# A change to a kernel

A Trainium2 kernel in raw Bass. Each change is traced through the code before it is run; then its result is given, and at the end why.

## The inputs

The reference program's inputs, by name, type and shape:

~~~text
x: float32 [16, 128, 256]
ctx_2048: float32 [16, 128, 256]
pos_BxS2: int32 [16, 128]
itok_BxS_4096_4607: int32 [16, 128]
L0_attn_wq: float32 [256, 256]
L0_attn_bq: float32 [256]
L0_attn_wk: float32 [256, 256]
L0_attn_bk: float32 [256]
L0_attn_wv: float32 [256, 256]
L0_attn_bv: float32 [256]
L0_attn_wo: float32 [256, 256]
L0_attn_bo: float32 [256]
L0_xattn_ssm_kernel: float32 [16, 256]
L0_xattn_D: float32 [16]
L0_ffn_gate_w: float32 [8, 256]
L0_ffn_w13: float32 [8, 512, 256]
L0_ffn_w2: float32 [8, 256, 256]
L0_ffn_sw1: float32 [256, 256]
L0_ffn_sw2: float32 [256, 256]
L0_ffn_sw3: float32 [256, 256]
L0_ffn_expert_bias: float32 [8]
L1_attn_Wq: float32 [256, 256]
L1_attn_Wk: float32 [256, 256]
L1_attn_Wv: float32 [256, 256]
L1_attn_Wo: float32 [256, 256]
L1_xattn_Wq: float32 [2048, 256]
L1_xattn_Wk: float32 [512, 256]
L1_xattn_Wv: float32 [512, 256]
L1_xattn_Wo: float32 [256, 2048]
L1_xattn_q_norm_w: float32 [128]
L1_xattn_k_norm_w: float32 [128]
L1_ffn_gate_w: float32 [16, 256]
L1_ffn_expert_gate_up: float32 [16, 352, 256]
L1_ffn_expert_down: float32 [16, 256, 176]
L1_ffn_shared_gate_up: float32 [1408, 256]
L1_ffn_shared_down: float32 [256, 704]
L1_ffn_shared_gate_vec: float32 [1, 256]
~~~

## The kernel

This version passes the check below. Parts that the changes do not touch are left out, as marked.

~~~python
from contextlib import ExitStack
import numpy as np
import concourse.bass as bass
from concourse import mybir
F32 = mybir.dt.float32
BF16 = mybir.dt.bfloat16
I32 = mybir.dt.int32
U32 = mybir.dt.uint32
ALU = mybir.AluOpType
ACT = mybir.ActivationFunctionType
AX = mybir.AxisListType
P = 128
NB = 16
D = 256
KC = D // P
NH = 16
LN_EPS = 1e-5
class Chain:
    def __init__(self, eng, sem, per, first=0):
        self.eng, self.sem, self.per, self.first = eng, sem, per, first
    def start(self, rnd):
        self.base, self.n = self.first + rnd * self.per, 0
# ... lines 23 to 29 left out
    def __init__(self, nc, ctx, name, parts, room=None):
        self.sem = ctx.enter_context(nc.semaphore(name + "_loaded"))
# ... lines 32 to 42 left out
class Room:
    def __init__(self, words):
        self.words, self.used = words, 0
    def take(self, shape):
        n = int(np.prod(shape[1:]))
        v = self.words[0:shape[0], self.used:self.used + n]
        self.used += n
        if len(shape) == 3:
            return v.rearrange("p (a b) -> p a b", a=shape[1])
        if len(shape) == 4:
            return v.rearrange("p (a b c) -> p a b c", a=shape[1], b=shape[2])
        return v
# ... lines 55 to 66 left out
def periods(eng, period, first=1, last=2):
# ... lines 68 to 76 left out
def each(eng, body, n=NB):
# ... lines 78 to 82 left out
    def sem(name):
        made.append(nc.alloc_semaphore(prefix + "_" + name))
        return made[-1]
# ... lines 86 to 99 left out
class ZeroRows:
    def __init__(self, nc, ctx, name, dram, rows, n):
        self.sem = ctx.enter_context(nc.semaphore(name + "_zeroed"))
        self.rows, self.n, self.total = rows, n, 16 * n
        self.dram = dram.rearrange("(n p r) d -> n p (r d)", p=P, n=n)
    def fetch(self, eng):
        for i in range(self.n):
            eng.dma_start(self.dram[i], self.rows).then_inc(self.sem, 16)
class Sorted:
# ... lines 109 to 113 left out
        self.base, self.slotf, self.slot = sb("base", [P, E]), sb("slotf", [P, NB, E]), sb("slot", [P, K, NB])
        self.slot_u = sb("slot_u", [P, K, NB], U32)
# ... lines 116 to 137 left out
    def place(self, nc, link, ps_rank, ps_count):
# ... lines 139 to 151 left out
    def experts(self, nc, link, number):
        E, T = self.E, self.T
# ... lines 154 to 162 left out
    link(nc.vector.tensor_reduce(amax, v, AX.X, ALU.max, apply_absolute_value=True))
# ... lines 164 to 173 left out
def attention_stage(nc, g, name, w, biases, causal, to_conv, ahead, mxw=None):
    HD = D // NH
    X, ident = g["X"], g["ident"]
    with ExitStack() as ctx:
        sb = lambda n, s, dt=F32: ctx.enter_context(nc.sbuf_tensor(f"{name}_{n}", s, dt))
        sem = stage_semaphores(nc, ctx, name)
# ... lines 180 to 183 left out
        xs = sb("xs", [P, D])
# ... lines 185 to 192 left out
        sums = [sb(f"sums{u}", [P, NH]) for u in range(2)]
# ... lines 194 to 207 left out
        ps_y = ps_o.rearrange("p a c s -> p a (c s)")
        xs_in = sem("xs_in")
        xT_done, xT_in = sem("xT_done"), sem("xT_in")
# ... lines 211 to 213 left out
        rec_ready, spread_ready, rT_done, rT_in, y_done, y_read = sem("rec_ready"), sem("spread_ready"), sem("rT_done"), sem("rT_in"), sem("y_done"), sem("y_read")
# ... lines 215 to 229 left out
        with nc.Block() as block:
# ... lines 231 to 257 left out
            def _(pe):
# ... lines 259 to 282 left out
                def scores(b):
# ... lines 284 to 289 left out
                    for c in range(KC):
                        for r in range(4):
                            rows = slice(32 * r, 32 * r + 32)
# ... lines 293 to 302 left out
                def values(b, u, c):
                    if c == 0:
                        pe.wait_ge(v_in, b + 1)
                        if to_conv:
                            pe.wait_ge(nT_in, count(b - 1))
                        pe.wait_ge(y_read, b)
                    pe.wait_ge(pT_in, b * PG + 3 + c)
                    for e in range(2):
                        for t in range(4):
                            h = 8 * c + 2 * t + e
                            m = nc.tensor.matmul(ps_o[32 * t:32 * t + 32, 0, c, :], vz[u][:, h, :], probT[:, h, :],
                                                 start=e == 0, stop=e == 1)
                    if c == KC - 1:
                        m.then_inc(pv_done, 1)
# ... lines 317 to 336 left out
                def period(k, u, has):
# ... lines 338 to 364 left out
            def _(act):
# ... lines 366 to 404 left out
                def period(k, u, has):
                    if has(1):
                        x_in(k + 1)
                    if has(-1):
                        probs_in(k - 1, 0)
                        probs_in(k - 1, 1)
                    if has(-3) and to_conv:
                        result_in(k - 3)
                    if has(-1):
                        probs_in(k - 1, 2)
                        probs_in(k - 1, 3)
                    if has(0):
                        exps(k, u, 0)
                        exps(k, u, 1)
                    if has(1):
                        queries(k + 1)
                    if has(-1):
                        sums_in(k - 1)
                    if has(0):
                        exps(k, u, 2)
                        exps(k, u, 3)
# ... lines 426 to 429 left out
            def _(dve):
                dve.wait_ge(w.sem, w.total)
                if causal:
                    nc.vector.tensor_copy(mask[:], g["causal"][:, :].unsqueeze(1).to_broadcast([P, 4, P]))
# ... lines 434 to 506 left out
                def period(k, u, has):
                    quantise = mxw and (not isinstance(k, int) or 2 <= k < NB - 2)
                    if has(-1):
                        reciprocals(k - 1, 1 - u)
                    if has(0):
                        row_max(k)
                    if quantise:
                        weight_scales(k - 2, u)
                    if has(1):
                        keys(k + 1)
                    if has(-1):
                        divide(k - 1)
                    if has(1):
                        values_in(k + 1, 1 - u)
                    if quantise:
                        weights_rounded(k - 2, u)
                    if has(-1):
                        result(k - 1, 1 - u)
# ... lines 525 to 528 left out
            def _(pool):
# ... lines 530 to 541 left out
                def period(k, u, has):
                    quantise = mxw and (not isinstance(k, int) or 2 <= k < NB - 2)
                    if has(-1):
                        spread_reciprocals(k - 1)
                    if quantise:
                        weights_scaled(k - 2, u)
                        weights_out(k - 2, u)
                    if has(-1):
                        pool.wait_ge(ve_ready, k)
                        nc.gpsimd.tensor_tensor(rstd[:, 0:1], ve[:, 0:1], g["mhalf"][:, 0:1], ALU.pow).then_inc(rstd_ready, 1)
                periods(pool, period, *span)
def conv_stage(nc, g, w, th):
    H, I = 16, 8
    N = I * I * NB
    X, ident, QT, xT, gate = g["X"], g["ident"], g["QT"], g["xT"], w["gate"]
    with ExitStack() as ctx:
        sb = lambda n, s, dt=F32: ctx.enter_context(nc.sbuf_tensor(f"conv_{n}", s, dt))
        sem = stage_semaphores(nc, ctx, "conv")
# ... lines 560 to 574 left out
        kv_ready, y_done, y_read, out_ready = sem("kv_ready"), sem("y_done"), sem("y_read"), sem("out_ready")
# ... lines 576 to 579 left out
        with nc.Block() as block:
            @block.gpsimd
            def _(pool):
# ... lines 583 to 593 left out
                def row(b, u):
                    pool.wait_ge(ve_ready, b + 1)
                    pool.wait_ge(x_out, count(b - 1))
                    nc.gpsimd.tensor_tensor(rstd[u][:, 0:1], ve[u][:, 0:1], g["mhalf"][:, 0:1], ALU.pow).then_inc(rstd_ready, 1)
                rounds2(pool, row, nothing)
            @block.tensor
            def _(pe):
                def head_pair(k):
                    h = 2 * k
                    for u in range(2):
# ... lines 604 to 606 left out
                        pe.wait_ge(y_read, count(2 * (h + u) - 2))
# ... lines 608 to 614 left out
                pe.wait_ge(y_read, 2 * H)
# ... lines 616 to 638 left out
            def _(act):
                act.wait_ge(w.sem, w.total)
                def head_pair(k):
                    for u in range(2):
                        h = 2 * k + u
                        act.wait_ge(y_done, count(h - 1))
                        nc.scalar.copy(toep[u][:, 1], toeps[:, bass.ds(h, 1), P:2 * P].rearrange("p a l -> p (a l)")).then_inc(far_ready, 1)
# ... lines 646 to 658 left out
            def _(dve):
# ... lines 660 to 666 left out
                def head_pair(k, ahead=True):
                    for u in range(2):
                        h = 2 * k + u
                        dve.wait_ge(y_done, h + 1)
                        for c in range(KC):
                            q = QT[:, c, bass.ds(h * I, I), :].unsqueeze(2).to_broadcast([P, I, I, NB])
                            dve.wait_ge(out_ready, count(2 * h + c - 1))
                            nc.vector.tensor_tensor(prod[c][:], y[u][:, c], q, ALU.mult).then_inc(y_read, 1)
                        if ahead:
                            diagonal(h + 2, u)
                        for c in range(KC):
                            dve.wait_ge(y_read, 2 * h + c + 1)
                            nc.vector.tensor_reduce(outT[:, c, bass.ds(h * I, I), :], prod[c].rearrange("p i j b -> p j b i"),
                                                    AX.X, ALU.add).then_inc(out_ready, 1)
# ... lines 681 to 684 left out
                def front(b, u):
                    cr.start(b)
                    dve.wait_ge(oT_done, b + 1)
                    nc.vector.tensor_tensor(res[u][:], yT[u], X[:, b, :], ALU.add).then_inc(res_in, 1)
# ... lines 689 to 702 left out
MXTILES = 40
assert MXTILES * P >= NB * P * MXK + MXE * (P - 1) - P + 1
def mx_limits(nc, link, v, amax, least, most):
    link(nc.vector.tensor_reduce(amax, v, AX.X, ALU.max, apply_absolute_value=True))
# ... lines 707 to 716 left out
def sparse_mx_stage(nc, g, w, th, q, w13q, w2q, pos_dram, cos_t, sin_t, zeroed, xbuf, ybuf, ahead):
    E, K, F = MXE, MXK, D
    QROWS, NPAIR = 2, NB // 2
    FIRST, DEPTH = 8, 4
    T, G = 4, MXTILES // 4
    NX = QROWS * K * D // MXBL
    X, ident, ident_b = g["X"], g["ident"], g["ident_b"]
    with ExitStack() as ctx:
        sb = lambda n, s, dt=F32: ctx.enter_context(nc.sbuf_tensor(f"mx_{n}", s, dt))
        bank = [ctx.enter_context(nc.psum_tensor(f"mx_bank{i}", [P, 512], F32)) for i in (0, 1, 4, 5, 6, 7)]
        bank16 = [ctx.enter_context(nc.psum_tensor(f"mx_half{i}", [P, 8, P], BF16)) for i in range(2)]
        sem = stage_semaphores(nc, ctx, "mx")
# ... lines 729 to 735 left out
        expert, slot_u = order.expert, order.slot_u
# ... lines 737 to 743 left out
        xs, xeT, hq, hqT = ([sb(f"{n}{u}", shape, BF16) for u in range(2)] for n, shape in (
            ("xs", [P, T, D]), ("xeT", [P, T, KC, P]), ("hq", [P, T, F]), ("hqT", [P, T, F // P, P])))
        sl = [sb(f"sl{u}", [P, F]) for u in range(T)]
        hv, hm, ysb = ([sb(f"{n}{u}", [P, T, D]) for u in range(2)] for n in ("hv", "hm", "ysb"))
# ... lines 748 to 750 left out
        got = [sb(f"got{i}", [P, K, D]) for i in range(DEPTH)]
# ... lines 752 to 758 left out
        ps_y = [bank[2 + u].rearrange("p (t d) -> p t d", t=2) for u in range(2)]
# ... lines 760 to 763 left out
        xv_ready, xq_ready, dx, scattered = sem("xv_ready"), sem("xq_ready"), sem("dve_x"), sem("scattered")
        up_done, ssilu, sh_ready, sT_done, sT_in, sy_done, acc_ready = (
            sem("up_done"), sem("ssilu"), sem("sh_ready"), sem("sT_done"), sem("sT_in"), sem("sy_done"), sem("acc_ready"))
        xs_in, y_stored = [sem(f"xs_in{u}") for u in range(2)], [sem(f"y_stored{u}") for u in range(2)]
# ... lines 768 to 771 left out
        got_in = [sem(f"got_in{i}") for i in range(DEPTH)]
        sums, ve_ready, rstd_ready, x_out, dback, fence = (
            sem("sums"), sem("ve_ready"), sem("rstd_ready"), sem("x_out"), sem("dve_back"), sem("fence"))
# ... lines 775 to 785 left out
        with nc.Block() as block:
            @block.sync
            def _(sp):
# ... lines 789 to 793 left out
                sp.wait_ge(scattered, 16 * K * NB)
                def period(j, u, has):
                    k = 2 * j + u
                    if has(0):
                        if not isinstance(k, int) or k >= 2:
                            sp.wait_ge(xe_done, k - 1)
                        sp.dma_start(xs[u][:], xbuf[bass.ds(k * T * P, T * P), :].rearrange("(t p) d -> p t d", p=P)).then_inc(xs_in[u], 16)
                    if has(-3):
                        sp.wait_ge(y_in, 2 * (k - 2))
                        sp.dma_start(ybuf[bass.ds((k - 3) * T * P, T * P), :].rearrange("(t p) d -> p t d", p=P),
                                     ysb[1 - u][:]).then_inc(y_stored[1 - u], 16)
                groups(period, sp, 0, 3)
            @block.tensor
            def _(pe):
# ... lines 808 to 840 left out
                def tokens_transposed(k):
                    u = k % 2
                    pe.wait_ge(xs_in[u], 16 * (k // 2) + 16)
# ... lines 844 to 891 left out
                pe.wait_ge(sh_ready, FIRST)
                pe.wait_ge(acc_ready, FIRST)
                all_groups()
                pe.wait_ge(h_ready, MXTILES)
                shared_rows(FIRST, NB)
            @block.scalar
            def _(act):
# ... lines 899 to 922 left out
                def period(j, u, has):
                    k = 2 * j + u
                    if has(1):
                        act.wait_ge(xe_done, k + 2)
                        if has(-1):
                            act.wait_ge(h_done, T * k)
                        nc.scalar.copy(xeT[1 - u].rearrange("p t c s -> p (t c) s"), ps_x[:]).then_inc(xe_in, 1)
                        for t in range(T):
                            act.wait_ge(h_done, T * (k + 1) + t + 1)
                            if has(0):
                                act.wait_ge(h_ready, T * k + t + 1)
                            nc.scalar.activation(sl[t][:], ps_h[t][:, 0:F], ACT.Silu).then_inc(silu_ready, 1)
                    if has(-1):
                        act.wait_ge(qh_done, k)
                        if has(-3):
                            act.wait_ge(y_done, 2 * (k - 2))
                        nc.scalar.copy(hqT[1 - u].rearrange("p t c s -> p (t c) s"), ps_q[:]).then_inc(qh_in, 1)
                        for i in range(2):
                            act.wait_ge(y_done, 2 * (k - 1) + i + 1)
                            if i == 0 and has(-3):
                                act.wait_ge(y_stored[1 - u], 16 * (j + (u - 1) // 2))
                            nc.scalar.copy(ysb[1 - u][:, 2 * i:2 * i + 2, :], ps_y[i]).then_inc(y_in, 1)
# ... lines 945 to 959 left out
            def _(dve):
# ... lines 961 to 992 left out
                order.mark(nc, ch.link, g["iota"], idxf).then_inc(mask_ready, 1)
# ... lines 994 to 999 left out
                nc.vector.tensor_tensor(topn[:], top[:], den[:, :].unsqueeze(1).to_broadcast([P, K, NB]), ALU.mult).then_inc(topn_ready, 1)
                dve.wait_ge(rank_done, 1)
                order.place(nc, ch.link, ps_rank, ps_count).then_inc(slots_ready, 1)
                order.experts(nc, ch.link, g["number"]).then_inc(map_ready, 1)
# ... lines 1004 to 1020 left out
                def accumulate(r):
                    dve.wait_ge(sy_done, r + 1)
                    nc.vector.tensor_tensor(acc[:, r, :], ps_sy, X[:, r, :], ALU.add).then_inc(acc_ready, 1)
                ch_ = Chain(dve, dh, 5)
                cc = Chain(dve, dc, 1)
                def period(j, u, has):
                    k = 2 * j + u
                    if has(0):
                        if has(-2):
                            dve.wait_ge(hq_ready, k - 1)
                        for t in range(T):
                            dve.wait_ge(silu_ready, T * k + t + 1)
                            nc.vector.tensor_tensor(hv[u][:, t, :], ps_h[t][:, F:2 * F], sl[t][:], ALU.mult).then_inc(h_ready, 1)
# ... lines 1034 to 1048 left out
                def combine(b):
                    dve.wait_ge(acc_ready, b + 1)
                    dve.wait_ge(got_in[b % DEPTH], 16 * K * (b // DEPTH + 1))
                    for k in range(K):
                        nc.vector.tensor_tensor(acc[:, b, :], acc[:, b, :], got[b % DEPTH][:, k, :], ALU.add).then_inc(sums, 1)
                        dve.wait_ge(sums, K * b + k + 1)
                    layer_norm_stats(nc, cb.link, acc[:, b, :], stats, mv[:, b, :], ve[:, b:b + 1], fence).then_inc(ve_ready, 1)
                def normalise(b):
                    dve.wait_ge(rstd_ready, b + 1)
                    nc.vector.tensor_scalar(X[:, b, :], acc[:, b, :], mv[:, b, 0:1], rstd[:, b:b + 1], ALU.subtract,
                                            ALU.mult).then_inc(x_out, 1)
# ... lines 1060 to 1065 left out
                dve.wait_ge(xq_ready, NPAIR)
# ... lines 1067 to 1087 left out
            def _(pool):
                pool.wait_ge(slots_ready, 1)
                pool.wait_ge(zeroed.sem, zeroed.total)
                for b in range(NB):
                    if b % QROWS == 0:
                        pool.wait_ge(xq_ready, b // QROWS + 1)
                    for k in range(K):
                        nc.gpsimd.indirect_dma_start(xbuf, bass.IndirectOffsetOnAxis(ap=slot_u[:, k, b:b + 1], axis=0),
                                                     xq[:, b, k, :], None).then_inc(scattered, 16)
                def period(j, u, has):
                    k = 2 * j + u
                    if has(0):
                        pool.wait_ge(hm_ready, k + 1)
                        nc.gpsimd.tensor_tensor(hv[u][:], hv[u][:], hm[u][:], ALU.subtract).then_inc(hr_ready, 1)
                groups(period, pool, 0, 0)
                def gather(b):
                    if b >= DEPTH:
                        pool.wait_ge(sums, K * (b - DEPTH + 1))
                    for k in range(K):
                        nc.gpsimd.indirect_dma_start(got[b % DEPTH][:, k, :], None, ybuf,
                                                     bass.IndirectOffsetOnAxis(ap=slot_u[:, k, b:b + 1], axis=0)).then_inc(got_in[b % DEPTH], 16)
                for u in range(2):
                    pool.wait_ge(y_stored[u], 16 * (G // 2))
                for b in range(DEPTH):
                    gather(b)
                for b in range(NB):
                    pool.wait_ge(ve_ready, b + 1)
                    nc.gpsimd.tensor_tensor(rstd[:, b:b + 1], ve[:, b:b + 1], g["mhalf"][:, 0:1], ALU.pow).then_inc(rstd_ready, 1)
# ... lines 1116 to 1131 left out
def woven(eng, slot, n=8):
# ... lines 1133 to 1140 left out
def cross_stage(nc, g, w, ctx_rows, cos_t, sin_t, ahead):
    H, KH, HD, HF = 16, 4, RHD, RHD // 2
    REP, NG, NT, NP_ = H // KH, KH, 2, H // 2
    EPS, SCALE = 1e-6, float(np.float32(1.0) / np.sqrt(np.float32(HD)))
    X, ident = g["X"], g["ident"]
    with ExitStack() as ctx:
        sb = lambda n, s, dt=F32: ctx.enter_context(nc.sbuf_tensor(f"x_{n}", s, dt))
# ... lines 1148 to 1151 left out
        xs, xT, cT = sb("xs", [P, D]), sb("xT", [P, KC, P]), sb("cT", [P, KC, P])
# ... lines 1153 to 1157 left out
        room = Room(g["xT"].rearrange("p b c s -> p (b c s)"))
# ... lines 1159 to 1162 left out
        mx, nb, sums, rsum = sb("mx", [P, H]), sb("nb", [P, H]), sb("sums", [P, H]), sb("rsum", [P, H])
# ... lines 1164 to 1167 left out
        F = [ps(f"F{i}", [P, REP, P]) for i in range(4)]
        ps_s = [ps(f"s{i}", [P, 2, NT * P]) for i in range(2)]
        ps_p = ps("p", [P, NT, 2, P])
        ps_y = ps_p.rearrange("p t e s -> p (t e s)")[:, 0:D]
        ps_o = ps("o", [P, REP, P])
        QBANK = (2, 3, 0, 1)
        sem = stage_semaphores(nc, ctx, "x")
# ... lines 1175 to 1179 left out
        with nc.Block() as block:
            @block.sync
            def _(sp):
                def row(b):
                    sp.wait_ge(S["xT_done"], b)
                    sp.dma_start(xs[:], X[:, b, :]).then_inc(S["xs_in"], 16)
                    sp.wait_ge(S["v_done"], 2 * b)
                    sp.dma_start(cT[:], ctx_rows[b] if isinstance(b, int) else
                                 ctx_rows[bass.ds(b, 1)].rearrange("a p c s -> p (a c) s")).then_inc(S["cT_in"], 16)
# ... lines 1189 to 1192 left out
            def _(pe):
# ... lines 1194 to 1211 left out
                def front(b, u, i):
                    if i == 0:
                        pe.wait_ge(S["xs_in"], 16 * b + 16)
# ... lines 1215 to 1217 left out
                        m.then_inc(S["xT_done"], 1)
# ... lines 1219 to 1245 left out
                def probs_transposed(b, i):
                    pe.wait_ge(S["p_ready"], NP_ * b + i + 1)
                    pe.wait_ge(S["pT_in"], NP_ * b + i)
                    if i == 0:
                        pe.wait_ge(S["y_read"], b)
# ... lines 1251 to 1254 left out
                def values(b, u, j):
                    pe.wait_ge(S["pT_in"], NP_ * b + 2 * j + 2)
                    pe.wait_ge(S["oT_in"], NG * b + j)
                    for kt in range(NT):
                        m = nc.tensor.matmul(ps_o.rearrange("p r d -> p (r d)"), v[u][:, kt, j * HD:(j + 1) * HD],
                                             pT[j % 2][:, kt].rearrange("p r s -> p (r s)"), start=kt == 0, stop=kt == NT - 1)
                    m.then_inc(S["pv_done"], 1)
# ... lines 1262 to 1287 left out
            def _(act):
# ... lines 1289 to 1295 left out
                def front(b, u, i):
                    if i == 0:
                        act.wait_ge(S["xT_done"], b + 1)
# ... lines 1299 to 1356 left out
            def _(dve):
# ... lines 1358 to 1408 left out
                def row_max(b, u, i):
# ... lines 1410 to 1413 left out
                    nc.vector.tensor_reduce(mx[:, hs], ps_s[i % 2][:], AX.X, ALU.max).then_inc(S["max_ready"], 1)
                    dve.wait_ge(S["max_ready"], NP_ * b + i + 1)
                    nc.vector.scalar_tensor_tensor(nb[:, hs], mx[:, hs], -1.0, rs[u][:, hs], ALU.mult, ALU.mult).then_inc(S["nb_ready"], 1)
                def normalise(b, i):
                    dve.wait_ge(S["exp_ready"], NP_ * b + i + 1)
                    nc.vector.reciprocal(rsum[:, 2 * i:2 * i + 2], sums[:, 2 * i:2 * i + 2]).then_inc(S["rsum_ready"], 1)
                    dve.wait_ge(S["rsum_ready"], NP_ * b + i + 1)
                    for e in range(2):
                        h = 2 * i + e
                        m = nc.vector.tensor_scalar(prob[i % 2][:, e, :], prob[i % 2][:, e, :], rsum[:, h:h + 1], None, ALU.mult)
                    m.then_inc(S["p_ready"], 1)
                def take_output(b):
                    dve.wait_ge(S["y_done"], b + 1)
                    nc.vector.tensor_tensor(res[:], ps_y, X[:, b, :], ALU.add).then_inc(S["y_read"], 1)
                def result(b):
                    cb.start(b)
                    dve.wait_ge(S["y_read"], b + 1)
# ... lines 1431 to 1460 left out
            def _(pool):
# ... lines 1462 to 1466 left out
                def front(b, u, i):
# ... lines 1468 to 1481 left out
                            nc.gpsimd.tensor_tensor(rk[t_][:], ssk[t_][:], g["mhalf"][:, 0:1].to_broadcast([P, KH]), ALU.pow)
# ... lines 1483 to 1487 left out
                    if i == 6:
                        pool.wait_ge(S["q_mean"], b + 1)
                        pool.wait_ge(S["rs_ready"], b)
                        nc.gpsimd.tensor_tensor(rq[:], ssq[:], g["mhalf"][:, 0:1].to_broadcast([P, H]), ALU.pow).then_inc(S["rq_ready"], 1)
                def deviation(b):
                    pool.wait_ge(S["ve_ready"], b + 1)
                    nc.gpsimd.tensor_tensor(rstd[:, 0:1], ve[:, 0:1], g["mhalf"][:, 0:1], ALU.pow).then_inc(S["rstd_ready"], 1)
# ... lines 1495 to 1500 left out
                    front(0, 0, i)
                woven(pool, slot)
                deviation(NB - 1)
RE, RK = 16, 4
FI = 176
# ... lines 1506 to 1518 stand in the diff
        sem = stage_semaphores(nc, ctx, "m")
        gw, wsg, wsd, weg, wed = w_sh["gate"], w_sh["gu"], w_sh["down"], w_ex["gu"], w_ex["down"]
        xT = g["xT"]
        acc = xT.rearrange("p b c s -> p b (c s)")
        lg, mx, th, sig = sb("lg", [P, NB, RE]), sb("mx", [P, NB]), sb("th", [P, NB]), sb("sig", [P, NB])
        pr, m8, idx, idxf = sb("pr", [P, NB, RE]), sb("m8", [P, NB, 8]), sb("idx", [P, NB, 8], U32), sb("idxf", [P, NB, 8])
        tops, wk = sb("tops", [P, NB]), sb("wk", [P, NB, RK])
# ... lines 1526 to 1534 stand in the diff
        ps_rank = bank[3][:, 0:NB * RE].rearrange("p (b e) -> p b e", e=RE)
        ps_count = bank[7][:, 0:RE]
        ps_t = [bank[u].rearrange("p (i s) -> p i s", s=P) for u in range(2)]
        ps_x = [bank[2 + u][:, 0:D].rearrange("p (c s) -> p c s", c=KC) for u in range(2)]
        ps_h = [bank[4 + u][:, 0:2 * FI] for u in range(2)]
        ps_y = [bank[6 + u][:, 0:D] for u in range(2)]
        qT_done, qT_in, l_done, lg_ready, exp_ready = sem("qT_done"), sem("qT_in"), sem("l_done"), sem("lg_ready"), sem("exp_ready")
        mask_ready, rank_done, slots_ready, map_ready, steps = (
# ... lines 1543 to 1550 stand in the diff
        sums = [sem(f"sums{u}") for u in range(2)]
        ve_ready, rstd_ready, x_out, dback, fence, stored = (
# ... lines 1553 to 1585 stand in the diff
                pe.wait_ge(w_sh.sem, w_sh.total)
                def rows_transposed(i):
                    pe.wait_ge(qT_in, count(i - 1))
                    for r in range(QROWS):
                        for c in range(KC):
                            m = nc.tensor.transpose(ps_q[i % 2][:, r, c, :], X[:, QROWS * i + r, c * P:(c + 1) * P], ident[:])
# ... lines 1592 to 1633 left out
                def tokens_transposed(k):
                    u = k % 2
                    pe.wait_ge(xs_in[u], 16 * (k // 2) + 16)
# ... lines 1637 to 1639 left out
                    m.then_inc(xT_done, 1)
# ... lines 1641 to 1655 left out
                def tile_down(k, e):
                    u = k % 2
                    pe.wait_ge(hT_in, k + 1)
                    pe.wait_ge(y_read, count(k - 1))
# ... lines 1660 to 1689 left out
                pe.wait_ge(w_ex.sem, w_ex.total)
                pe.wait_ge(acc_ready, FIRST)
                all_tiles()
                pe.wait_ge(y_read, TILES)
                shared_rows(FIRST, NB, lambda r, e: None)
            @block.scalar
            def _(act):
# ... lines 1697 to 1701 left out
                nc.scalar.activation(th[:].unsqueeze(2), ps_l[:, :, RE:RE + 1], ACT.Tanh, scale=0.5).then_inc(exp_ready, 1)
                def shared_silu(r, e):
# ... lines 1704 to 1706 left out
                    nc.scalar.activation(sls[e % 2][:], ps_h[e % 2][:, 0:FI], ACT.Silu).then_inc(ssilu, 1)
# ... lines 1708 to 1714 left out
                        m = nc.scalar.copy(hTs[0:LASTK, 5, :], ps_t[1][0:LASTK, 1, :])
                    m.then_inc(sT_in, 1)
                def shared_rows(lo, hi):
                    for r in range(lo, hi + 1):
                        for e in range(SE):
                            if r < hi:
# ... lines 1721 to 1728 stand in the diff
                            act.wait_ge(h_done, k)
                        nc.scalar.copy(xTt[1 - u][:], ps_x[1 - u][:]).then_inc(xT_in, 1)
                    if has(-1):
                        act.wait_ge(hT_done, k)
                        if has(-3):
                            act.wait_ge(y_done, k - 2)
                        nc.scalar.copy(hT[1 - u][:], ps_t[1 - u][0:FH, 0:2, :]).then_inc(hT_in, 1)
                    if has(0):
                        act.wait_ge(h_done, k + 1)
                        if has(-2):
                            act.wait_ge(h_ready, k - 1)
                        nc.scalar.activation(sl[u][:], ps_h[u][:, 0:FI], ACT.Silu).then_inc(silu_ready, 1)
                shared_rows(0, FIRST)
                tile_periods(act, tile_period, 1, 1)
                shared_rows(FIRST, NB)
            @block.vector
            def _(dve):
# ... lines 1746 to 1748 left out
                dve.wait_ge(l_done, NPAIR)
                ch.link(nc.vector.tensor_reduce(mx[:], ps_l[:, :, 0:RE], AX.X, ALU.max))
                nc.vector.tensor_tensor(lg[:], ps_l[:, :, 0:RE], bcast(mx[:, :], RE), ALU.subtract).then_inc(lg_ready, 1)
# ... lines 1752 to 1762 left out
                order.mark(nc, ch.link, g["iota"], idxf).then_inc(mask_ready, 1)
                nc.vector.tensor_scalar(sig[:], th[:], 0.5, 0.5, ALU.mult, ALU.add)
                ch.link(nc.vector.tensor_reduce(tops[:], m8[:, :, 0:RK], AX.X, ALU.add))
                ch.link(nc.vector.reciprocal(tops[:], tops[:]))
                ch.link(nc.vector.tensor_tensor(wk[:], m8[:, :, 0:RK], bcast(tops[:, :], RK), ALU.mult))
                dve.wait_ge(rank_done, 1)
                order.place(nc, ch.link, ps_rank, ps_count).then_inc(slots_ready, 1)
                order.experts(nc, ch.link, g["number"]).then_inc(map_ready, 1)
                ch.end()
                def shared_hidden(r, e):
                    n = SE * r + e
                    if e == 0:
                        dve.wait_ge(sT_done, count(2 * (r - 1)))
                    dve.wait_ge(ssilu, n + 1)
                    nc.vector.tensor_tensor(hs[r % 2][:, e * FI:(e + 1) * FI], ps_h[e % 2][:, FI:2 * FI], sls[e % 2][:],
                                            ALU.mult).then_inc(hs_ready, 1)
                def accumulate(r):
# ... lines 1780 to 1804 stand in the diff
                            if k:
                                dve.wait_ge(sums[u], RK * i + k)
                            nc.vector.scalar_tensor_tensor(acc[:, b, :], got[b % DEPTH][:, k, :], wk[:, b, k:k + 1], acc[:, b, :],
                                                           ALU.mult, ALU.add).then_inc(sums[u], 1)
                    for u in range(2):
                        b = 2 * i + u
                        dve.wait_ge(sums[u], RK * (i + 1))
                        layer_norm_stats(nc, cb.link, acc[:, b, :], stats[:, u, :], mv[:, b, :], ve[:, b:b + 1], fence).then_inc(ve_ready, 1)
                def normalise(i):
                    dve.wait_ge(rstd_ready, 2 * i + 2)
                    for b in (2 * i, 2 * i + 1):
                        nc.vector.tensor_scalar(X[:, b, :], acc[:, b, :], mv[:, b, 0:1], rstd[:, b:b + 1], ALU.subtract,
                                                ALU.mult).then_inc(x_out, 1)
                for r in range(FIRST):
                    for e in range(SE):
                        shared_hidden(r, e)
# ... lines 1821 to 1882 stand in the diff
                **{k: ([P, KC, D], t["L0_attn_" + k]) for k in ("wq", "wk", "wv", "wo")},
                "bqk": ([P, 2, KC], t["L0_attn_bqk"]), "bv": ([P, D], t["L0_attn_bv"].to_broadcast([P, D])),
                "bo": ([P, D], t["L0_attn_bo"].to_broadcast([P, D]))})
            kern = t["kern"][:, 1:2 * P + 1]
            toeplitz = bass.AP(tensor=kern.tensor, offset=kern.offset, ap=[[1, P], list(kern.ap[0]), [1, 2 * P]])
            w_conv = Loads(nc, part, "w_conv", {
                "toep": ([P, 16, 2 * P], toeplitz),
                "ctxT": ([P, KC, P, NB], t["ctxT"]), "anti": ([P, P], t["c_anti"]), "d": ([P, 16], t["D"].to_broadcast([P, 16])), "gate": ([P, KC, MXE], t["L0_ffn_gate"])})
            g["QT"] = part.enter_context(nc.sbuf_tensor("QT", [P, KC, P, NB], F32))
            with nc.Block() as block:
                @block.sync
                def _(sp):
                    sp.dma_start(g["X"][:], t["x"].rearrange("b s d -> s b d")).then_inc(started, 16)
                    for n in ("ident", "half", "causal", "mhalf", "iota", "tri", "number"):
# ... lines 1897 to 1902 left out
                def _(dve):
# ... lines 1904 to 1907 left out
                    nc.vector.tensor_copy(g["ident_b"][:], g["ident"][:]).then_inc(stored, 1)
# ... lines 1909 to 1921 left out
        sparse_mx_stage(nc, g, w_mx, th, mxq, w13q, w2q, t["pos"], cos_t, sin_t, zero_mx, scratch["mx_in"], scratch["mx_out"], ahead=[w_a1])
        first.close()
        with ExitStack() as outer:
            room = Room(mxq.rearrange("p g k -> p (g k)").bitcast(F32))
            w_sh = Loads(nc, outer, "w_sh", {
                "gate": ([P, KC, RE + 1], t["L1_ffn_gate"]),
                "gu": ([P, KC, SE, 2 * FI], t["L1_ffn_shared_gu"]), "down": ([P, -(-SE * FI // P), D], t["L1_ffn_shared_down"])},
                room)
            with ExitStack() as part:
                w_x = Loads(nc, part, "w_x", {
                    "wq": ([P, KC, 16 * RHD], t["L1_xattn_wq"]), "wk": ([P, KC, 4 * RHD], t["L1_xattn_wk"]),
                    "wv": ([P, KC, 4 * RHD], t["L1_xattn_wv"]), "wo": ([P, 16, D], t["L1_xattn_wo"]),
                    "nw": ([P, 2 * RHD], t["L1_xattn_nw"].to_broadcast([P, 2 * RHD]))})
                attention_stage(nc, g, "a1", w_a1, False, False, False, ahead=[w_x])
                cross_stage(nc, g, w_x, t["ctxT_rows"], cos_t, sin_t, ahead=[w_sh])
# ... lines 1937 to 1943 stand in the diff
def kernel(**inputs):
    import concourse.bacc as _bacc
    from concourse.bass_utils import run_bass_kernel_spmd as _run
    a = {k: np.asarray(v) for k, v in inputs.items()}
    h = {"x": a["x"]}
    for k in ("wq", "wk", "wv", "wo"):
        h["L0_attn_" + k] = kmajor(a["L0_attn_" + k])
    h["L0_attn_bqk"] = np.stack([a["L0_attn_bq"].reshape(KC, P).T, a["L0_attn_bk"].reshape(KC, P).T], 1)
# ... lines 1952 to 1954 left out
    h["kern"] = np.pad(a["L0_xattn_ssm_kernel"], ((0, 0), (P, 1)))
    h["D"] = a["L0_xattn_D"][None]
    h["L0_ffn_mxw"] = np.concatenate([a["L0_ffn_w13"].reshape(8, WROWS, P, D), a["L0_ffn_w2"].reshape(4, WROWS, P, D)],
# ... lines 1958 to 1969 left out
    h["L1_ffn_gate"] = kmajor(np.concatenate([a["L1_ffn_gate_w"], a["L1_ffn_shared_gate_vec"]], 0))
    h["L1_ffn_expert_gu"] = a["L1_ffn_expert_gate_up"].reshape(RE, 2 * FI, KC, P).transpose(3, 2, 0, 1)
    h["L1_ffn_expert_down"] = a["L1_ffn_expert_down"].transpose(2, 0, 1).reshape(2, FH, RE, D).transpose(1, 2, 0, 3)
    h["L1_ffn_shared_gu"] = a["L1_ffn_shared_gate_up"].reshape(2, SE, FI, KC, P).transpose(4, 3, 1, 0, 2).reshape(P, KC, SE, 2 * FI)
    down = a["L1_ffn_shared_down"].T
    h["L1_ffn_shared_down"] = np.pad(down, ((0, -len(down) % P), (0, 0))).reshape(-1, P, D).transpose(1, 0, 2)
    p = np.arange(P)
    h["c_ident"] = np.eye(P, dtype=np.float32)
    h["c_anti"] = np.eye(P, dtype=np.float32)[::-1]
    h["c_half"] = np.stack([(p // 16) % 2 == 0, (p // 16) % 2 == 1], 1).astype(np.float32)
    h["c_causal"] = np.where(p[None, :] <= p[:, None], 0.0, -1e30).astype(np.float32)
    h["c_iota"] = np.broadcast_to(np.arange(NH, dtype=np.float32), (P, NH))
    freq = np.float32(1) / np.power(np.float32(10000.0), np.arange(0, RHD, 2, dtype=np.float32) / np.float32(RHD))
# ... lines 1983 to 1988 stand in the diff
    for n, v in h.items():
        v = np.ascontiguousarray(v)
        arrays["in_" + n] = v
        t[n] = nc.dram_tensor("in_" + n, v.shape, mybir.dt.from_np(v.dtype), kind="ExternalInput").ap()
    out = nc.dram_tensor("out", (NB, P, D), F32, kind="ExternalOutput").ap()
# ... lines 1994 to 1996 left out
~~~

## The check

Each version is built for the chip and then run in the instruction-level simulator with its race detector on. The run must end, and the outputs must be finite and agree with the reference within bounds. A version can fail by a data race, a semaphore race, a deadlock, NaN or inf, wrong values, a read of memory that it has not written, or a refusal by the build. The simulator fills memory that was never written with NaN and refuses most reads of bytes that still belong to an earlier tile. The race detector takes semaphore waits and drains, with what follows from them, as order. Queue order serves between TensorE's matmuls and transposes, except in the row-tile case below; on another engine it does not order a compute instruction's write after an earlier compute instruction's read, whatever the distance. It also counts as data races, when nothing orders them, two engines on one PSUM bank and 32-partition quadrant, reads included; two matmuls from different row tiles of one tiling mode into one bank and quadrant; and two Pool instructions in which different Q7 cores both read or both write the same 16 partitions, the cores being counted from each operand's start partition. A wait on an engine's compute instruction covers its earlier compute instructions. Most reads of SBUF or PSUM bytes last written under another tensor's name are refused, padding included.

## Change 1, to the kernel above

~~~diff
--- before.py
+++ after.py
@@ -1506,13 +1506,14 @@
 FH = FI // 2
 SE = 704 // FI
 TILES = (NB * P * RK + RE * (P - 1)) // P
-def sparse_moe_stage(nc, g, w_sh, w_ex, zeroed, xbuf, ybuf, out):
+XW = RK + D
+def sparse_moe_stage(nc, g, w_sh, w_ex, places, zeroed, xbuf, ybuf, out):
     HID = SE * FI
     NCH, LASTK = -(-HID // P), HID % P
-    FIRST = 8
+    FIRST = 10
     QROWS, NPAIR = 2, NB // 2
-    DEPTH = 4
-    X, ident = g["X"], g["ident"]
+    DEPTH, NYB = 10, 4
+    X, XA, ident = g["X"], g["XA"], g["ident"]
     with ExitStack() as ctx:
         sb = lambda n, s, dt=F32: ctx.enter_context(nc.sbuf_tensor(f"m_{n}", s, dt))
         bank = [ctx.enter_context(nc.psum_tensor(f"m_bank{i}", [P, 512], F32)) for i in range(8)]
@@ -1526,9 +1527,11 @@
         order = Sorted(sb, RE, RK, TILES)
         expert, slot_u = order.expert, order.slot_u
         sls, hs, hTs = [sb(f"sls{u}", [P, FI]) for u in range(2)], [sb(f"hs{u}", [P, HID]) for u in range(2)], sb("hTs", [P, NCH, P])
-        xs, xTt, sl, h, hT, ysb = ([sb(f"{n}{u}", shape) for u in range(2)] for n, shape in (
-            ("xs", [P, D]), ("xTt", [P, KC, P]), ("sl", [P, FI]), ("h", [P, FI]), ("hT", [FH, 2, P]), ("ysb", [P, D])))
-        got = [sb(f"got{i}", [P, RK, D]) for i in range(DEPTH)]
+        xs, xTt, sl, h, hT = ([sb(f"{n}{u}", shape) for u in range(2)] for n, shape in (
+            ("xs", [P, XW]), ("xTt", [P, KC, P]), ("sl", [P, FI]), ("h", [P, FI]), ("hT", [FH, 2, P])))
+        ysb, place_u = [sb(f"ysb{i}", [P, D]) for i in range(NYB)], sb("place", [P, TILES], U32)
+        room = Room(weg.rearrange("p c e f -> p (c e f)"))
+        got = [room.take([P, RK, D]) for i in range(DEPTH)]
         stats, mv, ve, rstd = sb("stats", [P, 2, 6]), sb("mv", [P, NB, 2]), sb("ve", [P, NB]), sb("rstd", [P, NB])
         ps_q = [bank[u].rearrange("p (r c s) -> p r c s", r=QROWS, c=KC) for u in range(2)]
         ps_l = bank[2][:, 0:NB * (RE + 1)].rearrange("p (b e) -> p b e", e=RE + 1)
@@ -1543,8 +1546,8 @@
             sem("mask_ready"), sem("rank_done"), sem("slots_ready"), sem("map_ready"), sem("dve_route"))
         up_done, ssilu, hs_ready, sT_done, sT_in, sy_done, acc_ready = (
             sem("up_done"), sem("ssilu"), sem("hs_ready"), sem("sT_done"), sem("sT_in"), sem("sy_done"), sem("acc_ready"))
-        scattered = sem("scattered")
-        xs_in, y_stored = [sem(f"xs_in{u}") for u in range(2)], [sem(f"y_stored{u}") for u in range(2)]
+        scattered, places_in, place_ready = sem("scattered"), sem("places_in"), sem("place_ready")
+        xs_in, y_stored = [sem(f"xs_in{u}") for u in range(2)], [sem(f"y_stored{i}") for i in range(NYB)]
         xT_done, xT_in, h_done, silu_ready, h_ready = sem("xT_done"), sem("xT_in"), sem("h_done"), sem("silu_ready"), sem("h_ready")
         hT_done, hT_in, y_done, y_read = sem("hT_done"), sem("hT_in"), sem("y_done"), sem("y_read")
         got_in = [sem(f"got_in{i}") for i in range(DEPTH)]
@@ -1553,33 +1556,42 @@
             sem("ve_ready"), sem("rstd_ready"), sem("x_out"), sem("dve_back"), sem("fence"), sem("stored"))
         def tile_periods(eng, period, lead, lag):
             def peeled(k):
-                period(k // 2, k % 2, lambda i: 0 <= k + i < TILES)
-            lo, hi = 4, (TILES - 4) // 2
-            for k in range(-lead, lo):
+                period(k // 4, k % 4, lambda i: 0 <= k + i < TILES)
+            hi = (TILES - 4) // 4
+            for k in range(-lead, 4):
                 peeled(k)
-            with eng.Fori(lo // 2, hi) as j:
-                for u in range(2):
-                    period(j, u, lambda i: True)
-            for k in range(2 * hi, TILES + lag):
+            with eng.Fori(1, hi) as j:
+                for v in range(4):
+                    period(j, v, lambda i: True)
+            for k in range(4 * hi, TILES + lag):
                 peeled(k)
         with nc.Block() as block:
             @block.sync
             def _(sp):
+                sp.dma_start(XA[:, :, D:XW], places).then_inc(places_in, 16)
                 w_ex.fetch(sp)
                 sp.wait_ge(scattered, 16 * RK * NB)
-                def load(j, u, has):
-                    k = 2 * j + u
-                    if has(0):
-                        if not isinstance(k, int) or k >= 2:
-                            sp.wait_ge(xT_done, k - 1)
-                        sp.dma_start(xs[u][:], xbuf[bass.ds(k * P, P), :]).then_inc(xs_in[u], 16)
-                    if has(-4):
-                        sp.wait_ge(y_read, k - 3)
-                        sp.dma_start(ybuf[bass.ds((k - 4) * P, P), :], ysb[u][:]).then_inc(y_stored[u], 16)
-                tile_periods(sp, load, 0, 4)
-                for b in range(NB):
+                def load(j, v, has):
+                    k, u = 4 * j + v, v % 2
+                    if not isinstance(k, int) or k >= 2:
+                        sp.wait_ge(xT_done, k - 1)
+                        sp.wait_ge(place_ready, k - 1)
+                    sp.dma_start(xs[u][:], xbuf[bass.ds(k * P, P), :]).then_inc(xs_in[u], 16)
+                def values(b):
+                    sp.dma_start(got[b % DEPTH][:], ybuf[1 + b * P * RK:1 + (b + 1) * P * RK, :].rearrange(
+                        "(p k) d -> p k d", k=RK)).then_inc(got_in[b % DEPTH], 16)
+                def store(b):
                     sp.wait_ge(x_out, b + 1)
                     sp.dma_start(out[b], X[:, b, :]).then_inc(stored, 16)
+                tile_periods(sp, load, 0, 0)
+                for i in range(NYB):
+                    sp.wait_ge(y_stored[i], 16 * ((TILES + NYB - 1 - i) // NYB))
+                for b in range(NB):
+                    if b >= DEPTH:
+                        sp.wait_ge(sums[b % 2], RK * ((b - DEPTH) // 2 + 1))
+                    values(b)
+                for b in range(NB):
+                    store(b)
                 sp.wait_ge(stored, 16 * NB)
             @block.tensor
             def _(pe):
@@ -1721,8 +1733,8 @@
                                 shared_silu(r, e)
                             if r > lo and e < 2:
                                 shared_in(r - 1, e)
-                def tile_period(j, u, has):
-                    k = 2 * j + u
+                def tile_period(j, v, has):
+                    k, u = 4 * j + v, v % 2
                     if has(1):
                         act.wait_ge(xT_done, k + 2)
                         if has(-1):
@@ -1780,25 +1792,28 @@
                     dve.wait_ge(sy_done, r + 1)
                     nc.vector.scalar_tensor_tensor(acc[:, r, :], ps_y[0], sig[:, r:r + 1], X[:, r, :], ALU.mult,
                                                    ALU.add).then_inc(acc_ready, 1)
-                def tile_period(j, u, has):
-                    k = 2 * j + u
+                def tile_period(j, v, has):
+                    k, u = 4 * j + v, v % 2
                     if has(0):
                         dve.wait_ge(silu_ready, k + 1)
                         if has(-2):
                             dve.wait_ge(hT_done, k - 1)
                         nc.vector.tensor_tensor(h[u][:], ps_h[u][:, FI:2 * FI], sl[u][:], ALU.mult).then_inc(h_ready, 1)
+                    if has(1):
+                        dve.wait_ge(xs_in[1 - u], 16 * (2 * j + (v + 1) // 2 + 1))
+                        nc.vector.tensor_reduce(place_u[:, bass.ds(k + 1, 1)], xs[1 - u][:, D:XW], AX.X, ALU.max).then_inc(place_ready, 1)
                     if has(-1):
                         dve.wait_ge(y_done, k)
-                        if has(-3):
-                            dve.wait_ge(y_stored[1 - u], 16 * (j + (u - 1) // 2))
-                        nc.vector.tensor_copy(ysb[1 - u][:], ps_y[1 - u]).then_inc(y_read, 1)
+                        if has(-5):
+                            dve.wait_ge(y_stored[(v - 1) % NYB], 16 * (j + (v - 1) // NYB))
+                        nc.vector.tensor_copy(ysb[(v - 1) % NYB][:], ps_y[1 - u]).then_inc(y_read, 1)
                 cb = Chain(dve, dback, 2 * NB)
                 cb.start(0)
                 def combine(i):
                     dve.wait_ge(acc_ready, 2 * i + 2)
                     for u in range(2):
                         b = 2 * i + u
-                        dve.wait_ge(got_in[b % DEPTH], 16 * RK * (b // DEPTH + 1))
+                        dve.wait_ge(got_in[b % DEPTH], 16 * (b // DEPTH + 1))
                     for k in range(RK):
                         for u in range(2):
                             b = 2 * i + u
@@ -1821,62 +1836,57 @@
                     if r:
                         accumulate(r - 1)
                 accumulate(FIRST - 1)
-                tile_periods(dve, tile_period, 0, 1)
+                tile_periods(dve, tile_period, 1, 1)
                 for r in range(FIRST, NB):
                     for e in range(SE):
                         shared_hidden(r, e)
                     if r > FIRST:
                         accumulate(r - 1)
-                        combine(r - FIRST - 1)
-                        if r > FIRST + 1:
-                            normalise(r - FIRST - 2)
+                    combine(r - FIRST)
+                    if r > FIRST:
+                        normalise(r - FIRST - 1)
                 accumulate(NB - 1)
-                combine(NPAIR - 1)
-                normalise(NPAIR - 2)
+                for i in range(NB - FIRST, NPAIR):
+                    combine(i)
+                    normalise(i - 1)
                 normalise(NPAIR - 1)
                 cb.end()
             @block.gpsimd
             def _(pool):
                 pool.wait_ge(slots_ready, 1)
                 pool.wait_ge(zeroed.sem, zeroed.total)
+                pool.wait_ge(places_in, 16)
                 for k in range(RK):
                     for b in range(NB):
-                        nc.gpsimd.indirect_dma_start(xbuf, bass.IndirectOffsetOnAxis(ap=slot_u[:, k, b:b + 1], axis=0),
-                                                     X[:, b, :], None).then_inc(scattered, 16)
-                def gather(b):
-                    if b >= DEPTH:
-                        pool.wait_ge(sums[b % 2], RK * ((b - DEPTH) // 2 + 1))
-                    for k in range(RK):
-                        nc.gpsimd.indirect_dma_start(got[b % DEPTH][:, k, :], None, ybuf,
-                                                     bass.IndirectOffsetOnAxis(ap=slot_u[:, k, b:b + 1], axis=0)).then_inc(got_in[b % DEPTH], 16)
+                        nc.gpsimd.indirect_dma_start(xbuf[:, 0:D + 1 + k], bass.IndirectOffsetOnAxis(ap=slot_u[:, k, b:b + 1], axis=0),
+                                                     XA[:, b, 0:D + 1 + k], None).then_inc(scattered, 16)
                 def deviation(b):
                     pool.wait_ge(ve_ready, b + 1)
                     nc.gpsimd.tensor_tensor(rstd[:, b:b + 1], ve[:, b:b + 1], g["mhalf"][:, 0:1], ALU.pow).then_inc(rstd_ready, 1)
-                for u in range(2):
-                    pool.wait_ge(y_stored[u], 16 * ((TILES + 1 - u) // 2))
-                for b in range(DEPTH):
-                    gather(b)
+                for k in range(TILES):
+                    pool.wait_ge(place_ready, k + 1)
+                    pool.wait_ge(y_read, k + 1)
+                    nc.gpsimd.indirect_dma_start(ybuf, bass.IndirectOffsetOnAxis(ap=place_u[:, k:k + 1], axis=0),
+                                                 ysb[k % NYB][:], None).then_inc(y_stored[k % NYB], 16)
                 for b in range(NB):
-                    if b % 2 == 0 and b + DEPTH < NB:
-                        gather(b + DEPTH)
-                        gather(b + DEPTH + 1)
                     deviation(b)
 def build(nc, t, out):
     with ExitStack() as ctx:
         g = {}
         sb = lambda n, s, dt=F32: ctx.enter_context(nc.sbuf_tensor(n, s, dt))
-        for n, s in (("X", [P, NB, D]), ("ident", [P, P]), ("half", [P, 2]), ("causal", [P, P]), ("mhalf", [P, 1]), ("iota", [P, NH]),
-                     ("tri", [P, P]), ("number", [P, TILES]), ("zero", [P, 4 * D])):
+        for n, s in (("XA", [P, NB, XW]), ("ident", [P, P]), ("half", [P, 2]), ("causal", [P, P]), ("mhalf", [P, 1]), ("iota", [P, NH]),
+                     ("tri", [P, P]), ("number", [P, TILES]), ("zero", [P, 4 * XW])):
             g[n] = sb(n, s)
+        g["X"] = g["XA"][:, :, 0:D]
         for n in ("ident_b", "tri_b", "ones_b"):
             g[n] = sb(n, [P, P], BF16)
         g["freq_dram"] = t["c_freq"]
         started, stored = ctx.enter_context(nc.semaphore("started")), ctx.enter_context(nc.semaphore("stored"))
         mxq = sb("mxq", [P, WG, WROWS * D], BF16)
         g["xT"], th = sb("xT", [P, NB, KC, P]), sb("th", [P, NB, MXE])
-        scratch = {n: nc.dram_tensor(n, (rows * P, D), dt, kind="Internal").ap() for n, rows, dt in (
-            ("mx_in", MXTILES, BF16), ("mx_out", MXTILES, F32), ("moe_in", TILES + 1, F32), ("moe_out", TILES, F32))}
-        zero_mx = ZeroRows(nc, ctx, "mx", scratch["mx_in"], g["zero"][:].bitcast(BF16), MXTILES // 8)
+        scratch = {n: nc.dram_tensor(n, (rows * P, width), dt, kind="Internal").ap() for n, rows, width, dt in (
+            ("mx_in", MXTILES, D, BF16), ("mx_out", MXTILES, D, F32), ("moe_in", TILES + 1, XW, F32), ("moe_out", RK * NB + 1, D, F32))}
+        zero_mx = ZeroRows(nc, ctx, "mx", scratch["mx_in"], g["zero"][:, 0:4 * D].bitcast(BF16), MXTILES // 8)
         zero_moe = ZeroRows(nc, ctx, "moe", scratch["moe_in"], g["zero"][:], (TILES + 1) // 4)
         with ExitStack() as part:
             w_a0 = Loads(nc, part, "w_a0", {
@@ -1937,7 +1947,7 @@
             tables.close()
             w_ex = Loads(nc, outer, "w_ex", {
                 "gu": ([P, KC, RE, 2 * FI], t["L1_ffn_expert_gu"]), "down": ([FH, RE, 2, D], t["L1_ffn_expert_down"])})
-            sparse_moe_stage(nc, g, w_sh, w_ex, zero_moe, scratch["moe_in"], scratch["moe_out"], out)
+            sparse_moe_stage(nc, g, w_sh, w_ex, t["c_places"], zero_moe, scratch["moe_in"], scratch["moe_out"], out)
 def kmajor(w):
     o, k = w.shape
     return np.ascontiguousarray(w.T.reshape(k // P, P, o).transpose(1, 0, 2))
@@ -1983,6 +1993,8 @@
     h["c_freq"] = np.broadcast_to(freq.astype(np.float32), (P, RHD // 2))
     h["c_tri"] = np.triu(np.ones((P, P), np.float32), 1)
     h["c_number"] = np.broadcast_to(np.arange(TILES, dtype=np.float32), (P, TILES))
+    token = np.arange(NB)[None, :] * P + p[:, None]
+    h["c_places"] = (1 + RK * token[:, :, None] + np.arange(RK)).astype(np.float32)
     h["c_mhalf"] = np.full((P, 1), -0.5, np.float32)
     nc = _bacc.Bacc("TRN2", target_bir_lowering=False, num_devices=1)
     arrays, t = {}, {}
~~~

### Trace

1. The diff in order.
- Constants: `XW` = 260, `FIRST` 8→10, `DEPTH` 4→10, `NYB` = 4, and `XA` with `X` as its first 256 columns.
- Buffers: `xs` widens to 260, `ysb` becomes four buffers, and `place_u` [P, TILES] U32 is new. `got` moves into `weg`.
- Semaphores: `places_in`, `place_ready` and four `y_stored`.
- `tile_periods` unrolls by four.
- Sync loads places, x tiles and `values(b)`. The tile stores leave it.
- Scalar takes `v`. Vector adds the place reduction, new `y_stored` counts, lead 1 and a new combine schedule.
- Pool scatters wider rows into `xbuf` and scatters `ysb` into `ybuf`. The gathers go.
- Build: `zero` is 4*XW wide, `moe_in` is XW wide, `moe_out` has RK*NB+1 row blocks, and `c_places` is new.

2. Loop bounds. TILES = (8192 + 2032) // 128 = 79, so `hi` = 75 // 4 = 18. Peeled k runs from -lead to 3, the loop covers 4..71, and the tail starts at 72. Inside the loop `has(1)` reaches 72, a real tile. `has(-5)` is claimed true at k=4, where tile -1 does not exist. The wait there is `16 * (j + (v - 1) // NYB)` = 16*(1-1) = 0, so it is harmless.

3. `xs` reuse. Load k waits `xT_done` k-1 and `place_ready` k-1, so both readers of tile k-2 have finished. The vector wait for tile k+1 is `16 * (2 * j + (v + 1) // 2 + 1)`. At k=-1 (j=-1, v=3) it gives 16. At k=4 it gives 48, the third load of `xs[1]` (tiles 1, 3, 5). At k=77 (j=19, v=1) it gives 640, the 40th load of `xs[0]`. The next load on either semaphore waits for both readers, so no other increment can meet these waits.

4. `ysb` reuse. At k=5 (v=1), tile 4 goes to slot 0 and waits for 16, the store of tile 0. At k=8 (j=2, v=0), tile 7 goes to slot 3 and waits for 16, tile 3. At k=79 (j=19, v=3), tile 78 goes to slot 2 and waits for 304 = 19 stores, the last being tile 74. Pool waits `y_read` k+1 before each read of `ysb[k % NYB]`. Final waits are 20, 20, 20 and 19 stores, matching the 79 tiles.

5. Does the tile loop lock up? Place k+1 needs load k+1, which needs `xT_done` k and `place_ready` k, both from earlier tiles. The copy of tile k-1 needs the store of tile k-5, which Pool issues after place and copy k-5. Nothing points forward. Scalar's changed body uses only `k` and `u` in the printed lines.

6. Place values. `c_places` is 1 + 4*token + k. Scatter k writes columns `0:D + 1 + k`, hence k+1 places, and the zeroed remainder leaves the maximum at 1 + 4*token + k. Pool waits `zeroed.total` and `places_in` first. The largest value is 8192, exact in fp32, and `moe_out` has 8320 rows. `values(b)` reads rows 1 + 512b onward as (p k), the same numbering. Every row read is written once by a valid slot. Whether the builder takes the row pitch from the sliced `xbuf` AP is not shown, nor is its treatment of a U32 output on a max reduction.

7. Zeroing and space. `ZeroRows` with n=20 on 10240 rows gives four rows of 260 = 1040 words per partition, the width of `zero`. The mx form keeps 1024 words. `got` takes 10*1024 = 10240 words, and `weg` holds 2*16*352 = 11264. Elsewhere growth is about 320 bytes per partition, and the total cannot be formed.

8. Can `values(b)` overwrite weights in use? Sync waits all `y_stored`; each store follows `y_read`, which follows `y_done`, and a wait on PE covers its earlier matmuls. The weights are dead by then. The bytes keep the name of `weg`.

9. Combine. `got_in` now gets one DMA per row: b=0 waits 16, b=10 waits 32. Row 10 is loaded after `sums[0]` ≥ 4, and row 15 after `sums[1]` ≥ 12, the combine of row 5. At r=10 only `combine(0)` runs. At r=15 `combine(5)` needs `acc_ready` 12 and 15 have been made. The tail runs `combine` 6 and 7 and `normalise` 5, 6 and 7. Every pair appears once. Left-out PE code uses `FIRST` in ways not fully shown.

10. Where do unused slots go? There are 79*128 = 10112 slots and 8192 assignments, so 1920 rows keep place 0. Each writes `ybuf` row 0. Are these writes ordered? Pool's loop waits only `place_ready` k+1 and `y_read` k+1 before each `indirect_dma_start(ybuf, ...)`. Through the `ysb` reuse wait, copy k implies store k-4, but stores k-3 to k-1 may be in flight.

11. A middle case needs two tiles with padding within three of each other. An expert normally ends in a partial tile. The tail is surer: with about half a tile of padding per expert, some 72 tiles are used and roughly seven are wholly padding. Tiles 77 and 78 then both write row 0 through different semaphores. Store 78 has waited for store 74, not 77. The Trainium skill's DMA page says two DMAs through one engine or queue are not ordered, and only the completion semaphore orders them. It also asks for unique indices within one scatter; the padding tiles repeat index 0 up to 128 times in one DMA.

12. Does the value matter? Row 0 is never read, since `values` starts at row 1, so the outputs stay right. The check, however, counts accesses rather than uses. The 64 scatters into `xbuf` are unordered too, but go to distinct slots, so they do not show that overlapping rows are excused. How finely the detector resolves indirect destinations is not stated.

13. Weighing. The reuse of `weg`, the counts, the waits and the row numbering all close. What remains is write against write on row 0 of `moe_out`, from Pool's scatters up to four deep. It is expected to be reported as a data race if indirect rows are resolved; if they are not, the version should pass with correct values. The partial-row pitch and the U32 reduction are lesser doubts. The forecast is a data race, with moderate confidence.

Verdict before the run: it fails with a data race (chance of passing: 48 in 100).

### Result

The version was refused by the build.

~~~text
AssertionError: indirect_dma_start: the indexed AP [[260, 10240], [1, 257]] (in_ when in_offset is given, out when out_offset is given) must be contiguous. The chip reads each indexed row at base + index * (product of the sizes after the offset axis) and ignores the AP's strides. Index a contiguous view instead, for example flatten the tensor and multiply the indices by the real row stride.
  line 2006, in kernel: build(nc, t, out)
  line 1950, in build: sparse_moe_stage(nc, g, w_sh, w_ex, t["c_places"], zero_moe, scratch["moe_in"], scratch["moe_out"], out)
  line 1854, in sparse_moe_stage: @block.gpsimd
  line 1861, in _: nc.gpsimd.indirect_dma_start(xbuf[:, 0:D + 1 + k], bass.IndirectOffsetOnAxis(ap=slot_u[:, k, b:b + 1], axis=0),
~~~

## Trying a fix

The build refuses the scatter's output `xbuf[:, 0:D + 1 + k]`: at k = 0 it is `[[260, 10240], [1, 257]]`, rows of 257 with pitch 260. The chip would step by 257 per index, so slot s would land at 257*s. Change 1 brought this in by widening `moe_in` to `XW` = 260 and cutting each row short, so that scatter k carried only places 0 to k. Step 6 left the pitch open. Passing all of `xbuf` cures the address, but a full row gives the maximum of place 3 for every k. A repair that passes all of `xbuf` and keeps the maximum has to supply full rows whose largest place is k. Going from k = 3 down and clearing column `D + k` after each round does so; the clearing must wait for that round's reads, and the next round for the clearing. The scatter into `ybuf` already indexes full rows.

~~~diff
--- before.py
+++ after.py
@@ -1547,5 +1547,5 @@
         up_done, ssilu, hs_ready, sT_done, sT_in, sy_done, acc_ready = (
             sem("up_done"), sem("ssilu"), sem("hs_ready"), sem("sT_done"), sem("sT_in"), sem("sy_done"), sem("acc_ready"))
-        scattered, places_in, place_ready = sem("scattered"), sem("places_in"), sem("place_ready")
+        scattered, places_in, place_ready, cleared = sem("scattered"), sem("places_in"), sem("place_ready"), sem("cleared")
         xs_in, y_stored = [sem(f"xs_in{u}") for u in range(2)], [sem(f"y_stored{i}") for i in range(NYB)]
         xT_done, xT_in, h_done, silu_ready, h_ready = sem("xT_done"), sem("xT_in"), sem("h_done"), sem("silu_ready"), sem("h_ready")
@@ -1857,8 +1857,12 @@
                 pool.wait_ge(zeroed.sem, zeroed.total)
                 pool.wait_ge(places_in, 16)
-                for k in range(RK):
+                for k in reversed(range(RK)):
                     for b in range(NB):
-                        nc.gpsimd.indirect_dma_start(xbuf[:, 0:D + 1 + k], bass.IndirectOffsetOnAxis(ap=slot_u[:, k, b:b + 1], axis=0),
-                                                     XA[:, b, 0:D + 1 + k], None).then_inc(scattered, 16)
+                        nc.gpsimd.indirect_dma_start(xbuf, bass.IndirectOffsetOnAxis(ap=slot_u[:, k, b:b + 1], axis=0),
+                                                     XA[:, b, :], None).then_inc(scattered, 16)
+                    if k:
+                        pool.wait_ge(scattered, 16 * NB * (RK - k))
+                        nc.gpsimd.memset(XA[:, :, D + k:D + k + 1], 0.0).then_inc(cleared, 1)
+                        pool.wait_ge(cleared, RK - k)
                 def deviation(b):
                     pool.wait_ge(ve_ready, b + 1)
~~~

Both sides are now 260 wide and the indexed view is contiguous. The waits at 256, 512 and 768 count exactly the rounds issued, so they neither hang nor pass early, and `cleared` orders each memset before the next reads. The patch adds one semaphore. The larger risk was hidden by the build error: padding slots all scatter to row 0 of `ybuf`, with up to four such DMAs in flight. The U32 reduction is a lesser one. A pass is a little more likely than not. Chance of passing: 57 in 100.

The patched version failed with a data race.

~~~text
RaceCondition: Single-core race (core 0)
WRITE(moe_out) without proper synchronization with prior op WRITE(moe_out) that updates m_y_stored0 to 304, but this WRITE only waited on m_y_stored0 >= 288 since its last clear or decrement (186 increments before that are not counted). Both are SDMA packets (numbered per (queue, engine) ring, over the whole run, in the order their producers registered them): prior is packets on SWDGE queue 0 (qPoolDynamic) engines 1,2,3,4,5,6,7,8,9,10,11,12,13,14,15 (#200 on engine 0); current is packets on SWDGE queue 0 (qPoolDynamic) engines 0,1,2,3,4,5,6,7,8,9,10,11,12,13,14,15 (#201 on engine 0): the two  [cut]
[cut]
~~~

### A second try, on top of the first

The refused indirect view is gone: the run now reaches the scatters into `moe_out`, where the fault of steps 10 to 12 shows, which the build error had hidden. The message, whose tail is cut, sets packets #200 and #201 against each other. `m_y_stored0` reaches 304 = 16*19 with the store of tile 72. The later write knows only 288, from the reuse wait before the copy of tile 72. That write is likely tile 73's. Padding slots keep place 0, so both stores write row 0. The rewritten Pool loop waits for `place_ready` and `y_read` only. A repair that keeps row 0 shared has to supply completion of store k-1 before store k. One wait in Pool's loop covers every pair, since completions then chain; spare rows chosen by partition would still coincide between tiles.

~~~diff
--- before.py
+++ after.py
@@ -1871,4 +1871,6 @@
                     pool.wait_ge(place_ready, k + 1)
                     pool.wait_ge(y_read, k + 1)
+                    if k:
+                        pool.wait_ge(y_stored[(k - 1) % NYB], 16 * ((k - 1) // NYB + 1))
                     nc.gpsimd.indirect_dma_start(ybuf, bass.IndirectOffsetOnAxis(ap=place_u[:, k:k + 1], axis=0),
                                                  ysb[k % NYB][:], None).then_inc(y_stored[k % NYB], 16)
~~~

Tile 73 now waits for `y_stored[0]` at 304, and every other store waits likewise for its predecessor, so no two DMAs write row 0 together. The awaited store is already issued, so no deadlock arises, and the next increment of that semaphore comes from a later Pool store. Repeats of row 0 inside one DMA remain; earlier padded tiles passed with them, and row 0 is never read. The output loads and the combine have not yet been reached, which leaves some risk. Chance of passing: 80 in 100.

The patched version passed the check.

The pass confirms the full-width rows, the clearing between rounds and the chained stores together. The first patch was run without the chained stores and met the race; the chained stores were not tested without it, and the patched version was not run on a chip. The view is cured, but the last wait also orders stores that share no row, giving up their overlap; rounds into `xbuf` no longer overlap either. Row 0 is never read, so the race that the last wait removes could not have changed the outputs: the wait meets the check and mends no value. "after each round": `if k:` skips the last. Row 0 still repeats within one store.

## Why change 1 failed

One rule, from the build's message, decides the refusal: an indexed row's step is the product of the sizes after the offset axis, so the view's width has to equal its pitch. Before the change `xbuf` was passed whole, `D` wide. A second, from the Trainium skill's DMA page, decides the race that the first try met: sharing a queue or engine does not order two DMAs that write the same bytes; the ordering that the page gives is the completion semaphore. Before the change each tile store wrote its own rows of `ybuf`.

On a chip. The build refuses this version, so no program exists and nothing reaches a chip.

The trace in hindsight. Step 6 came to the faulty operand and left it: "Whether the builder takes the row pitch from the sliced `xbuf` AP is not shown". Step 13 then ranked it among "lesser doubts". `0:D + 1 + k` beside a width of `RK + D` shows a strided view for `k` = 0, 1 and 2; only `k` = 3 takes the full row. Step 6's maximum of 1 + 4*token + k therefore does not follow for the smaller `k`: it supposes rows at a pitch of 260, where the chip would step by 257, 258 or 259. Step 13's statement that the version should pass if indirect rows are not resolved is false for the same reason, since the build refuses it either way.

Steps 10 to 12 forecast the race on row 0 of `moe_out`. The build error hid it, and the first try's run reported it, so the verdict named a real second fault but not the one that stopped the build. Step 12's doubt about how the detector resolves indirect destinations is answered as far as that report goes. The U32 reduction doubted in steps 6 and 13 passed.

Step 7's 320 bytes count only `XA` and `zero`. Two more `ysb` buffers add 2048 bytes, `place_u` 316 and the two wider `xs` 32, while moving the old four `got` buffers out frees 16384.

To carry over. When a change slices the DRAM tensor that an indirect DMA indexes, compare the product of the sizes after the offset axis with the real row pitch for every value of the slice bound. By this build's message the indexed view must be contiguous. Where unused slots of different scatters share one destination row, order the DMAs that write it by completion, or give each slot its own row; within one scatter the DMA page asks for unique indices.
